# Gate-selection scratch moved from SBUF into a reserved PSUM bank, with the rotating bank ring shortened from seven to six

A Trainium2 kernel in raw Bass, reviewed for correctness before it was run.

## The reference

~~~python
import numpy as np
import jax
import jax.numpy as jnp
def _softmax(x, axis=-1):
    return jax.nn.softmax(x, axis=axis)
def _gelu(x):
    return jax.nn.gelu(x, approximate=True)
def _silu(x):
    return jax.nn.silu(x)
def _sigmoid(x):
    return jax.nn.sigmoid(x)
def _layernorm(x, axis=-1, eps=1e-05):
    m = jnp.mean(x, axis=axis, keepdims=True)
    v = jnp.var(x, axis=axis, keepdims=True)
    return (x - m) / jnp.sqrt(v + eps)
def _scatter_add(tgt, idx, src, axis=0):
    return tgt.at[idx].add(src)
def _segment_sum(src, seg, n):
    return jax.ops.segment_sum(src, seg, n)
kernel_name = 'mk_metaformer_d1_conv_nchw128_r2_545e35'
def setup_inputs(seed: int=0):
    np.random.seed(seed)
    _w = jnp.asarray
    def _rec_inputs():
        import jax
        import jax.numpy as jnp
        _gk = jax.random.key(seed)
        x = -0.000125 + 0.9999 * jax.random.normal(jax.random.fold_in(_gk, 1), (4, 64, 128, 128), jnp.float32)
        return x
    x = _rec_inputs()
    def _L0_conv_setup():
        import jax, jax.numpy as jnp
        import numpy as np
        def _conv1x1(x, W, b):
            return jnp.einsum('oc,bchw->bohw', W, x) + b[None, :, None, None]
        key = jax.random.key(seed)
        ks = jax.random.split(key, 9)
        B, Cin, H, W = (4, 64, 128, 128)
        Ck, Cv = (64, 64)
        s = 0.02
        return {'x': jax.random.normal(ks[0], (B, Cin, H, W), dtype=jnp.float32), 'Wk': jax.random.normal(ks[1], (Ck, Cin), dtype=jnp.float32) * s, 'bk': jax.random.normal(ks[2], (Ck,), dtype=jnp.float32) * s, 'Wq': jax.random.normal(ks[3], (Ck, Cin), dtype=jnp.float32) * s, 'bq': jax.random.normal(ks[4], (Ck,), dtype=jnp.float32) * s, 'Wv': jax.random.normal(ks[5], (Cv, Cin), dtype=jnp.float32) * s, 'bv': jax.random.normal(ks[6], (Cv,), dtype=jnp.float32) * s, 'Wr': jax.random.normal(ks[7], (Cin, Cv), dtype=jnp.float32) * s, 'br': jax.random.normal(ks[8], (Cin,), dtype=jnp.float32) * s, 'head_count': 8}
    _L0_conv_all = _L0_conv_setup()
    _L0_conv_in = {k: v for k, v in _L0_conv_all.items() if k in ('Wk', 'bk', 'Wq', 'bq', 'Wv', 'bv', 'Wr', 'br')}
    del _L0_conv_all
    def _L0_ffn_setup():
        import jax, jax.numpy as jnp
        import numpy as np
        B, N, D, C, E, K = (8, 4096, 64, 64, 8, 2)
        key = jax.random.key(seed)
        k0, k1, k2 = jax.random.split(key, 3)
        x = jax.random.normal(k0, (B, N, D), dtype=jnp.float32)
        router_w = jax.random.normal(k1, (D, E), dtype=jnp.float32) * 0.05
        router_b = jnp.zeros((E,), dtype=jnp.float32)
        expert_w = jax.random.normal(k2, (E, D, C), dtype=jnp.float32) * (1.0 / np.sqrt(D))
        expert_b = jnp.zeros((E, C), dtype=jnp.float32)
        return {'x': x, 'router_w': router_w, 'router_b': router_b, 'expert_w': expert_w, 'expert_b': expert_b}
    _L0_ffn_all = _L0_ffn_setup()
    _L0_ffn_in = {k: v for k, v in _L0_ffn_all.items() if k in ('router_w', 'router_b', 'expert_w', 'expert_b')}
    del _L0_ffn_all
    return {'x': x, 'L0_conv_Wk': _L0_conv_in['Wk'], 'L0_conv_bk': _L0_conv_in['bk'], 'L0_conv_Wq': _L0_conv_in['Wq'], 'L0_conv_bq': _L0_conv_in['bq'], 'L0_conv_Wv': _L0_conv_in['Wv'], 'L0_conv_bv': _L0_conv_in['bv'], 'L0_conv_Wr': _L0_conv_in['Wr'], 'L0_conv_br': _L0_conv_in['br'], 'L0_ffn_router_w': _L0_ffn_in['router_w'], 'L0_ffn_router_b': _L0_ffn_in['router_b'], 'L0_ffn_expert_w': _L0_ffn_in['expert_w'], 'L0_ffn_expert_b': _L0_ffn_in['expert_b']}
def reference(x, L0_conv_Wk, L0_conv_bk, L0_conv_Wq, L0_conv_bq, L0_conv_Wv, L0_conv_bv, L0_conv_Wr, L0_conv_br, L0_ffn_router_w, L0_ffn_router_b, L0_ffn_expert_w, L0_ffn_expert_b):
    import jax
    import jax.numpy as jnp
    def _L0_conv_ref(x, Wk, bk, Wq, bq, Wv, bv, Wr, br, head_count):
        import jax, jax.numpy as jnp
        import numpy as np
        def _conv1x1(x, W, b):
            return jnp.einsum('oc,bchw->bohw', W, x) + b[None, :, None, None]
        B, Cin, H, W = x.shape
        N = H * W
        Ck = Wk.shape[0]
        Cv = Wv.shape[0]
        hk = Ck // head_count
        hv = Cv // head_count
        k = jax.nn.relu(_conv1x1(x, Wk, bk).reshape(B, head_count, hk, N))
        q = jax.nn.relu(_conv1x1(x, Wq, bq).reshape(B, head_count, hk, N))
        v = _conv1x1(x, Wv, bv).reshape(B, head_count, hv, N)
        context = jnp.einsum('bhkn,bhvn->bhkv', k, v)
        attended = jnp.einsum('bhkv,bhkn->bhvn', context, q)
        agg = attended.reshape(B, Cv, H, W)
        return _conv1x1(agg, Wr, br)
    def _L0_ffn_ref(x, router_w, router_b, expert_w, expert_b):
        import jax, jax.numpy as jnp
        import numpy as np
        B, N, D, C, E, K = (8, 4096, 64, 64, 8, 2)
        router_probs = jax.nn.softmax(x @ router_w + router_b, axis=-1)
        top_p, top_i = jax.lax.top_k(router_probs, K)
        top_p = top_p / jnp.sum(top_p, axis=-1, keepdims=True)
        expert_out = jnp.einsum('bnd,edc->bnec', x, expert_w) + expert_b
        gathered = jnp.take_along_axis(expert_out, top_i[..., None], axis=2)
        return jnp.einsum('bnk,bnkc->bnc', top_p, gathered)
    def _gn(v, G=32, eps=1e-05):
        B_, C_, H_, W_ = v.shape
        g = v.reshape(B_, G, C_ // G, H_, W_)
        m = jnp.mean(g, axis=(2, 3, 4), keepdims=True)
        s = jnp.var(g, axis=(2, 3, 4), keepdims=True)
        return ((g - m) / jnp.sqrt(s + eps)).reshape(v.shape)
    def _ln_c(v, eps=1e-06):
        m = jnp.mean(v, axis=1, keepdims=True)
        s = jnp.var(v, axis=1, keepdims=True)
        return (v - m) / jnp.sqrt(s + eps)
    def _ln_t(v, eps=1e-05):
        m = jnp.mean(v, axis=-1, keepdims=True)
        s = jnp.var(v, axis=-1, keepdims=True)
        return (v - m) / jnp.sqrt(s + eps)
    def _to_tokens(v):
        B_, C_, H_, W_ = v.shape
        return v.reshape(B_, C_, H_ * W_).transpose(0, 2, 1)
    def _from_tokens(t, like):
        B_, C_, H_, W_ = like.shape
        return t.transpose(0, 2, 1).reshape(B_, C_, H_, W_)
    x = x + _L0_conv_ref(_ln_c(x), L0_conv_Wk, L0_conv_bk, L0_conv_Wq, L0_conv_bq, L0_conv_Wv, L0_conv_bv, L0_conv_Wr, L0_conv_br, 8)
    t = _to_tokens(x)
    t = t + _L0_ffn_ref(_ln_t(t), L0_ffn_router_w, L0_ffn_router_b, L0_ffn_expert_w, L0_ffn_expert_b)
    x = _from_tokens(t, x)
    return x
_drawn_inputs = setup_inputs
def setup_inputs(seed=0):
    import zlib
    import numpy as np
    out = dict(_drawn_inputs(seed))
    spreads = {'L0_ffn_router_b': (0.0, 0.1), 'L0_ffn_expert_b': (0.0, 0.295)}
    factors = {'L0_conv_br': 3.255}
    for name, (base, spread) in spreads.items():
        noise = np.random.default_rng([zlib.crc32(name.encode()), seed]).standard_normal(out[name].shape)
        drawn = base * np.exp(spread * noise) if base else spread * noise
        out[name] = jnp.asarray(drawn.astype(out[name].dtype))
    for name, factor in factors.items():
        out[name] = (out[name] * factor).astype(out[name].dtype)
    return out
~~~

## The kernel before

This version passed the check below.

Parts that the change does not touch are left out, as marked.

~~~python
from contextlib import ExitStack
import numpy as np
import concourse.bass as bass
from concourse import mybir
ALU = mybir.AluOpType
ACT = mybir.ActivationFunctionType
AX_X = mybir.AxisListType.X
F32 = mybir.dt.float32
F16 = mybir.dt.float16
BF16 = mybir.dt.bfloat16
P = 128
BATCH, C, HW = 4, 64, 128 * 128
HEADS = 8
E = 8
S = 2
U = 2
NT = 512
NJ = NT // P
NP = U * NT
SE = S * E
CHUNKS = E // 2 * S
KIND = 8
LO = 2.0 ** -11
EPS_CONV, EPS_FFN = 1e-6, 1e-5
BIG = 1e30
PAIRS = E // 2
W = 32
NLG = SE + 2 * S
PPB = HW // (S * NP)
GROUPS = BATCH * PPB
QG = 2 * U * NJ * S
QJ = 2 * U * NJ
SLOTS = 4
PER_SLOT = U * PAIRS // SLOTS
L_COLS, L_TURN, L_KEYS, L_AGAIN, L_ATTEND, L_ROUTE, L_GATES, L_TURN_GATES, L_EXPERTS = 1, 2, 3, 9, 11, 12, 14, 16, 17
STEPS = GROUPS + L_EXPERTS
ITERS = GROUPS * U * PAIRS
R_X, R_Q, R_X1, R_Z = 3, 8, 7, 4
def real(g):
    return 0 <= g < GROUPS
def folding(n, k):
    b, late = divmod(SLOTS * (n - L_ATTEND) + k + 2, SLOTS * PPB)
    return (b, late) if late < 4 and 0 <= b < BATCH else None
def iterations(n, k):
    i = PER_SLOT * (SLOTS * (n - L_EXPERTS) + k)
    return [j for j in range(i, i + PER_SLOT) if 0 <= j < ITERS]
def bank_uses():
    for n in range(STEPS):
        for k in range(SLOTS):
            if folding(n, k):
                yield "fold", *folding(n, k)
            if k == 0:
                if real(n - L_KEYS):
                    yield from (("keys", n - L_KEYS, s) for s in range(S))
                if real(n - L_COLS):
                    yield "stat_cols", n - L_COLS, 0
                if real(n - L_ROUTE - L_COLS):
                    yield "route_cols", n - L_ROUTE - L_COLS, 0
                if real(n - L_TURN):
                    yield from (("turned", n - L_TURN, u) for u in range(U))
            if k == 1:
                if real(n - L_KEYS):
                    yield "sums", n - L_KEYS, 0
                if real(n - L_TURN):
                    yield from (("back", n - L_TURN, u) for u in range(U))
            if k == 2:
                if real(n - L_ATTEND):
                    yield from (("attended", n - L_ATTEND, u) for u in range(U))
                if real(n - L_KEYS):
                    yield from (("queries", n - L_KEYS, s) for s in range(S))
            if k == 3:
                if real(n - L_TURN_GATES):
                    yield "gate_rows", n - L_TURN_GATES, 0
                if real(n):
                    yield "stat_rows", n, 0
                if real(n - L_ROUTE):
                    yield "route_rows", n - L_ROUTE, 0
            for i in iterations(n, k + 1):
                yield from (("spread", i, s) for s in range(S))
ROUND = 7
USE = {use: (i % ROUND, i // ROUND + 1) for i, use in enumerate(bank_uses())}
def constants():
    eye = np.eye(P, dtype=np.float32)
    half = np.arange(P) // C
    same = (half[:, None] == half[None, :]).astype(np.float32)
    centre = eye - same / C
    ch = np.arange(P) % C
    heads = (ch[:, None] // (C // HEADS) == ch[None, :] // (C // HEADS)).astype(np.float32)
    both = (ch[:, None] == ch[None, :]).astype(np.float32)
    kind, row_s, row_e = np.arange(P) // E % KIND, np.arange(P) // C, np.arange(P) % E
    parts = np.zeros((P, 3), np.float32)
    for j in range(3):
        parts[kind == 2 + j, j] = 1.0
        parts[kind == 5 + j, j] = LO
    first = np.broadcast_to(np.arange(E, 0, -1, dtype=np.float32), (P, E))
    means = np.zeros((P, 4, W), np.float32)
    for s in range(S):
        for k, col in enumerate((0, S, SE, SE + S)):
            means[half == s, k, col + s] = 1.0 / C
    bias_rows = np.zeros((P, P), np.float32)
    for r in range(P):
        if kind[r] >= 2:
            bias_rows[row_s[r] * E + row_e[r], r] = 1.0
    f32 = np.concatenate([eye, centre, same, heads, parts, first, means.reshape(P, 4 * W), bias_rows, both], axis=1)
    sel = np.zeros((P, PAIRS, P), np.float16)
    for p in range(PAIRS):
        for m in range(P):
            hit = row_e == 2 * p + m // C
            sel[hit & (kind == 0), p, m] = 1.0
            sel[hit & (kind == 1), p, m] = LO
    return np.ascontiguousarray(f32), sel.reshape(P, PAIRS * P), np.eye(P, dtype=np.float16)
def metaformer_block(nc, x, Wk, bk, Wq, bq, Wv, bv, Wr, br, router_w, router_b, expert_w, expert_b,
                     const32, const_sel, const_eye, out):
    x_t = x.rearrange("b c h w -> b c (h w)").rearrange("b c (s i n) -> b s c i n", s=S, n=NP)
    o_t = out.rearrange("b c h w -> b c (h w)").rearrange("b c (s i n) -> b s c i n", s=S, n=NT)
    with ExitStack() as ctx:
        def sb(name, shape, dt=F32):
            return ctx.enter_context(nc.sbuf_tensor(name, shape, dt))
        def sem(name):
            return ctx.enter_context(nc.semaphore(name))
# ... lines 121 to 139 left out
        ones16 = sb("ones16", [P, P], BF16)
        bq_col = sb("bq_col", [P, 1])
        br_col = sb("br_col", [P, 1])
        bv_row = sb("bv_row", [P, C])
        rb_row = sb("rb_row", [P, E])
        rw_nat = sb("rw_nat", [P, P])
        route_w = sb("route_w", [P, W])
        ew_nat = sb("ew_nat", [P, E // 2, C])
        ew = sb("ew", [P, E // 2, C])
        eb_in = sb("eb_in", [SE, P])
        eb_nat = sb("eb_nat", [P, P])
        eb_left = sb("eb_left", [P, 2, P])
        eb_part = sb("eb_part", [P, 3, P], BF16)
        eb_rows = sb("eb_rows", [P, P], BF16)
        xin = sb("xin", [P, R_X, NP])
        xsq = sb("xsq", [P, NP])
        stat_rows = sb("stat_rows", [P, U, P])
        xs = sb("xs", [P, U * NJ, 2 * S])
        xstat = sb("xstat", [P, 6, U * NJ * S])
        rstd = sb("rstd", [P, 2, U, NJ * S])
        xnT = sb("xnT", [P, 2, U, NJ, P + 2])
        xn = sb("xn", [P, 2, NP])
        keys = sb("keys", [P, S, NT])
        q = sb("q", [P, R_Q, S, NT])
        s_acc = sb("s_acc", [P, C + 2])
        sT_sb = sb("sT_sb", [C, P])
        ctx_sb = sb("ctx_sb", [P, C])
        ctxT_sb = sb("ctxT_sb", [C, P])
        att = sb("att", [P, P])
        x_again = sb("x_again", [P, 2, NP])
        x1 = sb("x1", [P, R_X1, NP])
        x1sq = sb("x1sq", [P, NP])
        route_rows = sb("route_rows", [P, U, P])
        lg = sb("lg", [P, 2, QJ, NLG])
        bstat = sb("bstat", [P, 5, QG])
        gstat = sb("gstat", [P, 6, QG])
        gl = sb("gl", [P, QG, E])
        gd = sb("gd", [P, 2, QG, E])
        gex = sb("gex", [P, QG, E])
        gk = sb("gk", [P, 2, QG, E])
        g2 = sb("g2", [P, QG, 2, E])
        gT = sb("gT", [P, QJ, P], F16)
        x1d = sb("x1d", [P, 2, S, NP])
        grows = sb("grows", [P, 2, NP], F16)
        gbs = sb("gbs", [P, R_Z, NT])
        z = sb("z", [P, S, R_Z, NT])
        osb = sb("osb", [P, 2, NP])
        bank = [ctx.enter_context(nc.psum_tensor(f"bank{i}", [P, NT], F32)) for i in range(8)]
        out_bank = bank[0]
        misc = bank[1:8]
        setup_bank = [bank[0], *misc[4:7]]
        identity_in = sem("identity_in")
        const_in = sem("const_in")
        cleared = sem("cleared")
        keys_in = sem("keys_in")
        weights_in = sem("weights_in")
        weights_by_pool = sem("weights_by_pool")
        set_dve = sem("set_dve")
        set_pe = sem("set_pe")
        set_pool = sem("set_pool")
        bias_spread = sem("bias_spread")
        bias_in = sem("bias_in")
        x_in = [sem(f"x_in{i}") for i in range(R_X)]
        x_again_in = [sem(f"x_again_in{i}") for i in range(2)]
        x1d_in = [sem(f"x1d_in{i}") for i in range(2)]
        stored = [sem(f"stored{i}") for i in range(2)]
        filled = [sem(f"filled{i}") for i in range(ROUND)]
        taken = [sem(f"taken{i}") for i in range(ROUND)]
        x_squared = sem("x_squared")
        xstat_dve = sem("xstat_dve")
        xstat_root = sem("xstat_root")
        x1_squared = sem("x1_squared")
        gate_dve = sem("gate_dve")
        dev_root = sem("dev_root")
        exp_done = sem("exp_done")
        high_done = sem("high_done")
        low_done = sem("low_done")
        z_pool = sem("z_pool")
        prod_done = sem("prod_done")
        out_done = sem("out_done")
        N_XSTAT, N_GATE = 7, 27
        N_SET_CLEAR, N_SET_KQ, N_SET_V, N_SET_KEYS, N_SET_DVE = 3, 9, 12, 15, 20
        N_SET_BIAS, N_SET_POOL = 4, 14
        N_KEYS_IN, N_LOADS, N_POOL_LOADS = S * 2 + 1, S * 2 + 2, S * 4 + 1
        def upto(eng, signal, n):
            if n > 0:
                eng.wait_ge(signal, n)
        def bank_of(use):
            return misc[USE[use][0]]
        def when_filled(eng, use):
            m, nth = USE[use]
            eng.wait_ge(filled[m], nth)
            return misc[m]
        def when_taken(eng, use):
            m, nth = USE[use]
            eng.wait_ge(taken[m], nth)
        def when_free(eng, use):
            m, nth = USE[use]
            upto(eng, taken[m], nth - 1)
            return misc[m]
        def filled_of(use):
            return filled[USE[use][0]]
        def taken_of(use):
            return taken[USE[use][0]]
        block = ctx.enter_context(nc.Block())
        @block.sync
        def _(sp):
# ... lines 247 to 277 left out
                load_x(g)
            sp.wait_ge(cleared, 1)
            for s in range(S):
                rows = slice(C * s, C * s + C)
                sp.dma_start(w_nat[rows, 0, rows], Wk).then_inc(keys_in, 16)
                sp.dma_start(w_nat[rows, 1, rows], Wq).then_inc(keys_in, 16)
            sp.dma_start(bk_row[0:1, 0, :], bk.rearrange("(a c) -> a c", a=1)).then_inc(keys_in, 16)
            for s in range(S):
                rows = slice(C * s, C * s + C)
                sp.dma_start(bq_col[rows, :], bq.rearrange("(c a) -> c a", a=1)).then_inc(weights_in, 16)
                sp.dma_start(br_col[rows, :], br.rearrange("(c a) -> c a", a=1)).then_inc(weights_in, 16)
            sp.dma_start(bv_row[:, :], bv.rearrange("(a c) -> a c", a=1).to_broadcast([P, C])).then_inc(weights_in, 16)
            sp.dma_start(rb_row[:, :], router_b.rearrange("(a c) -> a c", a=1).to_broadcast([P, E])
                         ).then_inc(weights_in, 16)
            sp.dma_start(sel[:, :, :].rearrange("p a b -> p (a b)"), const_sel).then_inc(const_in, 16)
            sp.dma_start(eye16[:, :], const_eye).then_inc(const_in, 16)
            for n in range(STEPS):
                if real(n - L_EXPERTS - 1):
                    store(n - L_EXPERTS - 1, 1)
                if n + 1 >= R_X and real(n + 1):
                    load_x(n + 1)
                if real(n - L_EXPERTS):
                    store(n - L_EXPERTS, 0)
                if real(n - L_AGAIN):
                    load_again(n - L_AGAIN)
                if real(n - L_EXPERTS + 2):
                    spread(n - L_EXPERTS + 2)
            store(GROUPS - 1, 1)
            for i in range(2):
                sp.wait_ge(stored[i], 16 * S * U * GROUPS // 2)
        def over_experts(a):
            return a.unsqueeze(2).to_broadcast([P, QG, E])
        def by_half(a):
            return a.rearrange("p (a s) e -> p a s e", s=S)
        gT_rows = gT[:, :, :].rearrange("p a (s k e) -> p (a s) k e", s=S, k=KIND)
        def gate_copies(kind, copies):
            return g2[:, :, kind, :].unsqueeze(2).to_broadcast([P, QG, copies, E])
        def iteration(i):
            g, k = divmod(i, U * PAIRS)
            return g, k // PAIRS, k % PAIRS
        def quad_in(n, k, phase):
            p, late = divmod(SLOTS * (n - L_GATES) + k - 1 - phase, 2 * SLOTS)
            return p if late == 0 and 0 <= p < GROUPS // 2 else None
        @block.gpsimd
        def _(pool):
            for tile in (w_nat, rw_nat, eb_in):
                pool.memset(tile[:], 0.0).then_inc(cleared, 1)
            pool.wait_ge(cleared, 3)
            for s in range(S):
                rows = slice(C * s, C * s + C)
                pool.dma_start(w_nat[0:C, 2, rows], Wv).then_inc(weights_by_pool, 16)
                pool.dma_start(rw_nat[rows, E * s:E * s + E], router_w).then_inc(weights_by_pool, 16)
                pool.dma_start(ew_nat[rows, :, :], expert_w.rearrange("(p a) d c -> a d p c", a=2)[s]
                               ).then_inc(weights_by_pool, 16)
                pool.dma_start(eb_in[E * s:E * s + E, rows], expert_b).then_inc(weights_by_pool, 16)
            pool.dma_start(w_nat[0:C, 3, 0:C], Wr).then_inc(weights_by_pool, 16)
            n_set = [0]
            def then(ins):
                n_set[0] += 1
                ins.then_inc(set_pool, 1)
                pool.wait_ge(set_pool, n_set[0])
            def square_x(g, u):
                if u == 0:
                    pool.wait_ge(x_in[g % R_X], 32 * (g // R_X + 1))
                    if g:
                        when_filled(pool, ("stat_rows", g - 1, 0))
                half = xin[:, g % R_X, u * NT:(u + 1) * NT]
                pool.tensor_tensor(xsq[:, u * NT:(u + 1) * NT], half, half, ALU.mult).then_inc(x_squared, 1)
            def product(i):
                g, u, j = iteration(i)
                if u == 0 and j == 0:
                    pool.wait_ge(x1d_in[g % 2], 64 * (g // 2 + 1))
                when_taken(pool, ("spread", i, 1))
                upto(pool, prod_done, S * (i - R_Z + 1))
                pool.tensor_tensor(z[:, 1, i % R_Z, :], gbs[:, i % R_Z, :], x1d[:, g % 2, 1, u * NT:(u + 1) * NT],
                                   ALU.mult).then_inc(z_pool, 1)
            for n in range(STEPS):
                for k in range(SLOTS):
# ... lines 356 to 360 left out
                if n == 1:
                    pool.wait_ge(keys_in, 16 * N_KEYS_IN)
                    then(pool.tensor_copy(bk_part[0:1, 0, :], bk_row[0:1, 0, :]))
                    then(pool.tensor_tensor(bk_row[0:1, 1, :], bk_row[0:1, 0, :], bk_part[0:1, 0, :], ALU.subtract))
                    then(pool.tensor_copy(bk_part[0:1, 1, :], bk_row[0:1, 1, :]))
                    then(pool.tensor_tensor(bk_row[0:1, 2, :], bk_row[0:1, 1, :], bk_part[0:1, 1, :], ALU.subtract))
                    assert n_set[0] == N_SET_BIAS
                if n == L_ATTEND:
                    pool.wait_ge(identity_in, 16)
                    pool.wait_ge(set_dve, N_SET_DVE)
                    then(pool.tensor_copy(eb_part[:, 0, :], eb_nat[:, :]))
                    then(pool.tensor_tensor(eb_left[:, 0, :], eb_nat[:, :], eb_part[:, 0, :], ALU.subtract))
                    then(pool.tensor_copy(eb_part[:, 1, :], eb_left[:, 0, :]))
                    then(pool.tensor_tensor(eb_left[:, 1, :], eb_left[:, 0, :], eb_part[:, 1, :], ALU.subtract))
                    then(pool.tensor_copy(eb_part[:, 2, :], eb_left[:, 1, :]))
                    then(pool.tensor_scalar(eb_left[:, 0, :], eb_part[:, 0, :], part_scale[:, 0:1], None, ALU.mult))
                    then(pool.tensor_scalar(eb_left[:, 1, :], eb_part[:, 1, :], part_scale[:, 1:2], None, ALU.mult))
                    then(pool.tensor_tensor(eb_left[:, 0, :], eb_left[:, 0, :], eb_left[:, 1, :], ALU.add))
                    then(pool.tensor_scalar(eb_left[:, 1, :], eb_part[:, 2, :], part_scale[:, 2:3], None, ALU.mult))
                    then(pool.tensor_tensor(eb_rows[:, :], eb_left[:, 0, :], eb_left[:, 1, :], ALU.add))
                    assert n_set[0] == N_SET_POOL
        @block.scalar
        def _(act):
# ... lines 384 to 400 left out
                        when_filled(act, ("keys", g - 2, s))
                nc.scalar.copy(xn[:, g % 2, u * NT:(u + 1) * NT], bank[:, :]).then_inc(taken_of(("back", g, u)), 1)
            def take_stat_rows(g):
                bank = when_filled(act, ("stat_rows", g, 0))
                nc.scalar.copy(stat_rows[:, :, :].rearrange("p u n -> p (u n)"), bank[:, 0:U * P]
                               ).then_inc(taken_of(("stat_rows", g, 0)), 1)
            def take_stat_cols(g):
                bank = when_filled(act, ("stat_cols", g, 0))
                upto(act, xstat_dve, g * N_XSTAT)
                nc.scalar.copy(xs[:, :, :], bank[:, 0:U * P].rearrange("p (a r) -> p a r", r=W)[:, :, 0:2 * S]
                               ).then_inc(taken_of(("stat_cols", g, 0)), 1)
            def root_x(g):
                act.wait_ge(xstat_dve, g * N_XSTAT + 4)
                nc.scalar.activation(xstat[:, 4, :], xstat[:, 3, :], ACT.Sqrt).then_inc(xstat_root, 1)
            def take_route_rows(g):
                bank = when_filled(act, ("route_rows", g, 0))
                nc.scalar.copy(route_rows[:, :, :].rearrange("p u n -> p (u n)"), bank[:, 0:U * P]
                               ).then_inc(taken_of(("route_rows", g, 0)), 1)
            def take_route_cols(g):
                bank = when_filled(act, ("route_cols", g, 0))
                upto(act, gate_dve, (g // 2 - 2) * N_GATE + 8)
                half = g % 2 * U * NJ
                nc.scalar.copy(lg[:, g // 2 % 2, half:half + U * NJ, :],
                               bank[:, 0:U * P].rearrange("p (a r) -> p a r", r=W)[:, :, 0:NLG]
                               ).then_inc(taken_of(("route_cols", g, 0)), 1)
            def square_x1(g, u):
                when_taken(act, ("attended", g, u))
                if g:
                    when_filled(act, ("route_rows", g - 1, 0))
                nc.scalar.activation(x1sq[:, u * NT:(u + 1) * NT], x1[:, g % R_X1, u * NT:(u + 1) * NT], ACT.Square
                                     ).then_inc(x1_squared, 1)
            def root_dev(p):
                act.wait_ge(gate_dve, p * N_GATE + 4)
                nc.scalar.activation(bstat[:, 4, :], bstat[:, 0, :], ACT.Sqrt).then_inc(dev_root, 1)
            def exponent(p):
                act.wait_ge(gate_dve, p * N_GATE + 16)
                nc.scalar.activation(gex[:, :, :], gd[:, 0], ACT.Exp).then_inc(exp_done, 1)
                nc.scalar.activation(gstat[:, 5, :], gstat[:, 2, :], ACT.Exp).then_inc(exp_done, 1)
            def high(p):
                act.wait_ge(gate_dve, p * N_GATE + 26)
                if p:
                    when_filled(act, ("gate_rows", 2 * p - 1, 0))
                for kind, k0, copies in ((0, 0, 1), (1, 2, 3)):
                    nc.scalar.copy(gT_rows[:, :, k0:k0 + copies, :], gate_copies(kind, copies)).then_inc(high_done, 1)
            def low(p):
                act.wait_ge(gate_dve, p * N_GATE + 27)
                for kind, k0, copies in ((0, 1, 1), (1, 5, 3)):
                    nc.scalar.activation(gT_rows[:, :, k0:k0 + copies, :], gate_copies(kind, copies), ACT.Copy,
                                         scale=1.0 / LO).then_inc(low_done, 1)
            def take_gate_rows(g):
                bank = when_filled(act, ("gate_rows", g, 0))
                upto(act, prod_done, (g - 1) * U * PAIRS * S)
                nc.scalar.copy(grows[:, g % 2, :], bank[:, :].bitcast(F16)).then_inc(taken_of(("gate_rows", g, 0)), 1)
            def copy_gates(i):
                bank = when_filled(act, ("spread", i, 1))
                upto(act, z_pool, i - R_Z + 1)
                nc.scalar.copy(gbs[:, i % R_Z, :], bank[:, :]).then_inc(taken_of(("spread", i, 1)), 1)
            gate_steps = {0: root_dev, 5: exponent, 7: high, 8: low}
            def spread_key_bias():
                act.wait_ge(set_pool, N_SET_BIAS)
                act.wait_ge(set_dve, N_SET_CLEAR)
                for k in range(3):
                    nc.scalar.copy(bk_wide[0:1, k, :, :],
                                   bk_row[0:1, k, :].unsqueeze(1).to_broadcast([1, NT // C, C])
                                   ).then_inc(bias_spread, 1)
                act.wait_ge(bias_spread, 3)
                for s in range(S):
                    for k in range(3):
                        act.dma_start(bk_rows[C * s + k:C * s + k + 1, :, :], bk_wide[0:1, k, :, :]
                                      ).then_inc(bias_in, 16)
                act.wait_ge(weights_in, 16 * N_LOADS)
            for n in range(STEPS):
                if n == L_TURN:
# ... lines 474 to 508 left out
        def _(dve):
# ... lines 510 to 515 left out
            def newton(out, root, variance, work):
                return [lambda: dve.scalar_tensor_tensor(work[0], root, -0.5, root, ALU.mult, ALU.mult),
                        lambda: dve.tensor_tensor(work[1], work[0], variance, ALU.mult),
                        lambda: dve.scalar_tensor_tensor(out, work[1], 1.5, root, ALU.add, ALU.mult)]
            def halves(a):
                return a.rearrange("p (a s) -> p a s", s=S)
            def x_deviations(g, k0, k1):
                own = g * N_XSTAT
                mean, square = xs[:, :, 0:S], xs[:, :, S:2 * S]
                steps = [
                    lambda: dve.scalar_tensor_tensor(halves(xstat[:, 0, :]), mean, -1.0, mean, ALU.mult, ALU.mult),
                    lambda: dve.tensor_tensor(halves(xstat[:, 1, :]), halves(xstat[:, 0, :]), square, ALU.add),
                    lambda: dve.tensor_scalar(xstat[:, 2, :], xstat[:, 1, :], 0.0, EPS_CONV, ALU.max, ALU.add),
                    lambda: dve.reciprocal(xstat[:, 3, :], xstat[:, 2, :]),
                    *newton(rstd[:, g % 2].rearrange("p u a -> p (u a)"), xstat[:, 4, :], xstat[:, 2, :],
                            (xstat[:, 5, :], xstat[:, 0, :]))]
# ... lines 532 to 540 left out
            def normalise(g, u):
# ... lines 542 to 545 left out
                dve.tensor_tensor(xnT[:, g % 2, u, :, 1:P + 1].rearrange("p j (s c) -> p j s c", s=S),
                                  bank[:, :].rearrange("p (j s c) -> p j s c", j=NJ, s=S),
                                  halves(rstd[:, g % 2, u, :]).unsqueeze(3).to_broadcast([P, NJ, S, C]), ALU.mult
                                  ).then_inc(taken_of(("turned", g, u)), 1)
            def add_sums(g):
# ... lines 551 to 553 left out
                else:
                    when_taken(dve, ("sums", g - 1, 0))
                    ins = dve.tensor_tensor(s_acc[:, :], bank[:, 0:C + 2], s_acc[:, :], ALU.add)
                ins.then_inc(taken_of(("sums", g, 0)), 1)
            def fold(b, k):
# ... lines 559 to 562 left out
                elif k == 1:
                    for rows, total in ((slice(0, C), 0), (slice(C, P), C + 1)):
                        ins = dve.scalar_tensor_tensor(ctx_sb[rows, :], bv_row[rows, :], s_acc[rows, total:total + 1],
                                                       bank[rows, 0:C], ALU.mult, ALU.add)
                elif k == 2:
                    ins = dve.tensor_tensor(ctxT_sb[:, :], bank[0:C, 0:P], same_head, ALU.mult)
                else:
                    if b:
                        for u in range(U):
                            when_filled(dve, ("attended", b * PPB - 1, u))
                    ins = dve.tensor_copy(att[:, :].rearrange("p (s c) -> p s c", s=S),
                                          bank[:, 0:C].unsqueeze(1).to_broadcast([P, S, C]))
                ins.then_inc(taken_of(use), 1)
            def residual(g, u):
                bank = when_filled(dve, ("attended", g, u))
                half = slice(u * NT, (u + 1) * NT)
                if u == 0:
                    dve.wait_ge(x_again_in[g % 2], 32 * (g // 2 + 1))
                    if g >= R_X1:
                        dve.wait_ge(out_done, (g - R_X1) * U + U)
                        dve.wait_ge(x1d_in[g % 2], 64 * ((g - R_X1) // 2 + 1))
                dve.scalar_tensor_tensor(x1[:, g % R_X1, half], bank[:, :], br_col[:, 0:1], x_again[:, g % 2, half],
                                         ALU.add, ALU.add).then_inc(taken_of(("attended", g, u)), 1)
            def gates(p, k0, k1):
                own = p * N_GATE
                half = p % 2
                mean, square = lg[:, half, :, SE:SE + S], lg[:, half, :, SE + S:SE + 2 * S]
                first = first_wins.unsqueeze(1).to_broadcast([P, QG, E])
                over_dev = over_experts(bstat[:, 3, :])
                def start():
                    for i in range(2):
                        when_taken(dve, ("route_cols", 2 * p + i, 0))
                    return dve.scalar_tensor_tensor(halves(bstat[:, 0, :]), mean, -1.0, mean, ALU.mult, ALU.mult)
                def rooted():
                    dve.wait_ge(dev_root, p + 1)
                    return dev[0]()
                def choose():
                    dve.wait_ge(exp_done, p * 2 + 2)
                    return dve.tensor_tensor(gl[:, :, :], gex[:, :, :], gk[:, 0], ALU.mult)
                def gate():
                    upto(dve, low_done, p * 2)
                    return dve.tensor_tensor(g2[:, :, 1, :], gl[:, :, :], over_experts(gstat[:, 4, :]), ALU.mult)
                def left():
                    dve.wait_ge(high_done, p * 2 + 2)
                    return dve.tensor_tensor(g2[:, :, :, :], g2[:, :, :, :], gT_rows[:, :, 0:3:2, :], ALU.subtract)
                def scale():
                    return dve.tensor_tensor(by_half(gl[:, :, :]),
                                             lg[:, half, :, 0:SE].rearrange("p a (s e) -> p a s e", s=S),
                                             by_half(over_dev), ALU.mult)
                def tied(j):
                    return lambda: dve.scalar_tensor_tensor(gk[:, j], gd[:, j], 0.0, first, ALU.is_ge, ALU.mult)
                def lowest(j):
                    return lambda: dve.tensor_reduce(gstat[:, 1, :], gk[:, j], AX_X, ALU.max)
                def mask(j):
                    return lambda: dve.tensor_tensor(gk[:, j], gk[:, j], over_experts(gstat[:, 1, :]), ALU.is_equal)
                dev = newton(bstat[:, 3, :], bstat[:, 4, :], bstat[:, 2, :], (bstat[:, 1, :], bstat[:, 0, :]))
                steps = [
                    start,
                    lambda: dve.tensor_tensor(halves(bstat[:, 1, :]), halves(bstat[:, 0, :]), square, ALU.add),
                    lambda: dve.tensor_scalar(bstat[:, 2, :], bstat[:, 1, :], 0.0, EPS_FFN, ALU.max, ALU.add),
                    lambda: dve.reciprocal(bstat[:, 0, :], bstat[:, 2, :]),
                    rooted, dev[1], dev[2],
                    scale,
                    lambda: dve.tensor_tensor(gl[:, :, :], gl[:, :, :],
                                              rb_row[:, :].unsqueeze(1).to_broadcast([P, QG, E]), ALU.add),
                    lambda: dve.tensor_reduce(gstat[:, 0, :], gl[:, :, :], AX_X, ALU.max),
                    lambda: dve.tensor_tensor(gd[:, 0], gl[:, :, :], over_experts(gstat[:, 0, :]), ALU.subtract),
                    tied(0), lowest(0), mask(0),
                    lambda: dve.scalar_tensor_tensor(gd[:, 1], gk[:, 0], -BIG, gd[:, 0], ALU.mult, ALU.add),
                    lambda: dve.tensor_reduce(gstat[:, 2, :], gd[:, 1], AX_X, ALU.max),
                    lambda: dve.tensor_tensor(gd[:, 1], gd[:, 1], over_experts(gstat[:, 2, :]), ALU.subtract),
                    tied(1), lowest(1), mask(1),
                    lambda: dve.tensor_tensor(gk[:, 0], gk[:, 0], gk[:, 1], ALU.add),
                    choose,
                    lambda: dve.tensor_scalar(gstat[:, 3, :], gstat[:, 5, :], 1.0, None, ALU.add),
                    lambda: dve.reciprocal(gstat[:, 4, :], gstat[:, 3, :]),
                    gate,
                    lambda: dve.tensor_tensor(g2[:, :, 0, :], g2[:, :, 1, :], over_dev, ALU.mult),
                    left]
                assert len(steps) == N_GATE
                for k in range(k0, k1):
                    if k:
                        dve.wait_ge(gate_dve, own + k)
                    steps[k]().then_inc(gate_dve, 1)
            gates_by_phase = {8: (26, 27), 0: (0, 4), 2: (4, 9), 3: (9, 12), 4: (12, 16), 6: (16, 20), 7: (20, 26)}
            def product(i):
                g, u, j = iteration(i)
                if u == 0 and j == 0:
                    dve.wait_ge(x1d_in[g % 2], 64 * (g // 2 + 1))
                bank = when_filled(dve, ("spread", i, 0))
                upto(dve, prod_done, S * (i - R_Z + 1))
                dve.tensor_tensor(z[:, 0, i % R_Z, :], bank[:, :], x1d[:, g % 2, 0, u * NT:(u + 1) * NT], ALU.mult
                                  ).then_inc(taken_of(("spread", i, 0)), 1)
            def result(g, u):
                t = g * U + u
                half = slice(u * NT, (u + 1) * NT)
                dve.wait_ge(prod_done, (t + 1) * CHUNKS)
                if g >= 2:
                    dve.wait_ge(stored[g % 2], 16 * S * U * (g // 2))
                dve.tensor_tensor(osb[:, g % 2, half], out_bank[:, :], x1[:, g % R_X1, half],
                                  ALU.add).then_inc(out_done, 1)
            def less_mean(k, rows, width):
                then(dve.tensor_reduce(w_mean[0:rows, k:k + 1], w_nat[0:rows, k, 0:width], AX_X, ALU.add))
                then(dve.tensor_scalar(w_mean[0:rows, k:k + 1], w_mean[0:rows, k:k + 1], -1.0 / C, None, ALU.mult))
                if k < 2:
                    then(dve.scalar_tensor_tensor(w_cen[:, k, :], same_half, w_mean[:, k:k + 1], w_nat[:, k, :],
                                                  ALU.mult, ALU.add))
                else:
                    then(dve.tensor_scalar(w_cen[0:C, k, :], w_nat[0:C, k, :], w_mean[0:C, k:k + 1], None, ALU.add))
            def set_weights():
                b0, b1, b2, b3 = setup_bank
                dve.wait_ge(identity_in, 16)
                dve.wait_ge(keys_in, 16 * N_KEYS_IN)
                less_mean(0, P, P)
# ... lines 677 to 684 left out
                for s in range(S):
                    rows = slice(C * s, C * s + C)
                    then(dve.tensor_copy(wq_4[rows, :].rearrange("p (u c) -> p u c", u=U),
                                         b0[rows, P + C * s:P + C * s + C].unsqueeze(1).to_broadcast([C, U, C])), False)
                assert n_set[0] == N_SET_KEYS
                dve.wait_ge(set_pe, 2)
                then(dve.tensor_copy(wvT[:, :], b3[:, 0:C]), False)
                then(dve.tensor_copy(wrT[0:C, :], b3[0:C, C:P]), False)
                then(dve.tensor_copy(ew[:, :, :].rearrange("p a c -> p (a c)"), b1[:, 0:E // 2 * C]), False)
                then(dve.tensor_tensor(route_w[:, :], b2[:, P:P + W], route_mean_w, ALU.add), False)
                then(dve.tensor_copy(eb_nat[:, :], b2[:, 0:P]))
                assert n_set[0] == N_SET_DVE
# ... lines 697 to 731 left out
        def _(pe):
# ... lines 733 to 877 left out
            def set_weights():
                b0, b1, b2, b3 = setup_bank
                pe.wait_ge(weights_in, 16 * N_LOADS)
                pe.wait_ge(weights_by_pool, 16 * N_POOL_LOADS)
# ... lines 882 to 936 left out
_INS = ['x', 'L0_conv_Wk', 'L0_conv_bk', 'L0_conv_Wq', 'L0_conv_bq', 'L0_conv_Wv', 'L0_conv_bv', 'L0_conv_Wr',
        'L0_conv_br', 'L0_ffn_router_w', 'L0_ffn_router_b', 'L0_ffn_expert_w', 'L0_ffn_expert_b']
_OUTS = [((BATCH, C, 128, 128), 'float32')]
def kernel(**inputs):
# ... lines 941 to 947 left out
    for name, a in [(n, inputs[n]) for n in _INS] + list(const.items()):
        a = _np.ascontiguousarray(a)
        arrays[f"in_{name}_dram"] = a
        args.append(nc.dram_tensor(f"in_{name}_dram", a.shape, _mybir.dt.from_np(a.dtype), kind="ExternalInput").ap())
    for i, (shape, dtype) in enumerate(_OUTS):
        dt = _mybir.dt.from_np(_np.dtype(dtype))
        args.append(nc.dram_tensor(f"out_{i}_dram", shape, dt, kind="ExternalOutput").ap())
    metaformer_block(nc, *args)
    r = _run(nc, [arrays], core_ids=[0])
    got = tuple(r.results[0][f"out_{i}_dram"] for i in range(len(_OUTS)))
    return got[0]
~~~

## The change

The routing and top-2 gate arithmetic keeps most of its working values in one PSUM bank instead of the SBUF tiles `gl`, `gd`, `g2` and half of `gk`, so many Vector instructions of the gate chain take one operand from PSUM and one from SBUF. Bank 7 is withdrawn from the rotating ring and split into `g_own` and `g_all`, which are reused in place through the 27 gate steps and end as the two gate kinds that ScalarE copies into `gT`. `ROUND` and `misc` shrink, and `setup_bank` shifts, to match. The arithmetic is meant to stay the same.

~~~diff
--- before.py
+++ after.py
@@ -76,9 +76,9 @@
                 if real(n - L_ROUTE):
                     yield "route_rows", n - L_ROUTE, 0
             for i in iterations(n, k + 1):
                 yield from (("spread", i, s) for s in range(S))
-ROUND = 7
+ROUND = 6
 USE = {use: (i % ROUND, i // ROUND + 1) for i, use in enumerate(bank_uses())}
 def constants():
     eye = np.eye(P, dtype=np.float32)
     half = np.arange(P) // C
@@ -172,23 +172,22 @@
         route_rows = sb("route_rows", [P, U, P])
         lg = sb("lg", [P, 2, QJ, NLG])
         bstat = sb("bstat", [P, 5, QG])
         gstat = sb("gstat", [P, 6, QG])
-        gl = sb("gl", [P, QG, E])
-        gd = sb("gd", [P, 2, QG, E])
         gex = sb("gex", [P, QG, E])
-        gk = sb("gk", [P, 2, QG, E])
-        g2 = sb("g2", [P, QG, 2, E])
+        gk = sb("gk", [P, QG, E])
         gT = sb("gT", [P, QJ, P], F16)
         x1d = sb("x1d", [P, 2, S, NP])
         grows = sb("grows", [P, 2, NP], F16)
         gbs = sb("gbs", [P, R_Z, NT])
         z = sb("z", [P, S, R_Z, NT])
         osb = sb("osb", [P, 2, NP])
         bank = [ctx.enter_context(nc.psum_tensor(f"bank{i}", [P, NT], F32)) for i in range(8)]
         out_bank = bank[0]
-        misc = bank[1:8]
-        setup_bank = [bank[0], *misc[4:7]]
+        misc = bank[1:7]
+        setup_bank = [bank[0], *misc[3:6]]
+        g2 = bank[7][:, :].rearrange("p (k a e) -> p k a e", k=2, e=E)
+        g_own, g_all = g2[:, 0], g2[:, 1]
         identity_in = sem("identity_in")
         const_in = sem("const_in")
         cleared = sem("cleared")
         keys_in = sem("keys_in")
@@ -310,9 +309,9 @@
         def by_half(a):
             return a.rearrange("p (a s) e -> p a s e", s=S)
         gT_rows = gT[:, :, :].rearrange("p a (s k e) -> p (a s) k e", s=S, k=KIND)
         def gate_copies(kind, copies):
-            return g2[:, :, kind, :].unsqueeze(2).to_broadcast([P, QG, copies, E])
+            return g2[:, kind].unsqueeze(2).to_broadcast([P, QG, copies, E])
         def iteration(i):
             g, k = divmod(i, U * PAIRS)
             return g, k // PAIRS, k % PAIRS
         def quad_in(n, k, phase):
@@ -433,9 +432,9 @@
                 act.wait_ge(gate_dve, p * N_GATE + 4)
                 nc.scalar.activation(bstat[:, 4, :], bstat[:, 0, :], ACT.Sqrt).then_inc(dev_root, 1)
             def exponent(p):
                 act.wait_ge(gate_dve, p * N_GATE + 16)
-                nc.scalar.activation(gex[:, :, :], gd[:, 0], ACT.Exp).then_inc(exp_done, 1)
+                nc.scalar.activation(gex[:, :, :], g_own, ACT.Exp).then_inc(exp_done, 1)
                 nc.scalar.activation(gstat[:, 5, :], gstat[:, 2, :], ACT.Exp).then_inc(exp_done, 1)
             def high(p):
                 act.wait_ge(gate_dve, p * N_GATE + 26)
                 if p:
@@ -597,48 +596,50 @@
                     dve.wait_ge(dev_root, p + 1)
                     return dev[0]()
                 def choose():
                     dve.wait_ge(exp_done, p * 2 + 2)
-                    return dve.tensor_tensor(gl[:, :, :], gex[:, :, :], gk[:, 0], ALU.mult)
+                    return dve.tensor_tensor(g_own, g_all, gex[:, :, :], ALU.mult)
                 def gate():
                     upto(dve, low_done, p * 2)
-                    return dve.tensor_tensor(g2[:, :, 1, :], gl[:, :, :], over_experts(gstat[:, 4, :]), ALU.mult)
+                    return dve.tensor_tensor(g_all, g_own, over_experts(gstat[:, 4, :]), ALU.mult)
                 def left():
                     dve.wait_ge(high_done, p * 2 + 2)
-                    return dve.tensor_tensor(g2[:, :, :, :], g2[:, :, :, :], gT_rows[:, :, 0:3:2, :], ALU.subtract)
+                    return dve.tensor_tensor(g2, g2, gT_rows[:, :, 0:3:2, :].rearrange("p a k e -> p k a e"),
+                                             ALU.subtract)
                 def scale():
-                    return dve.tensor_tensor(by_half(gl[:, :, :]),
+                    return dve.tensor_tensor(by_half(g_own),
                                              lg[:, half, :, 0:SE].rearrange("p a (s e) -> p a s e", s=S),
                                              by_half(over_dev), ALU.mult)
-                def tied(j):
-                    return lambda: dve.scalar_tensor_tensor(gk[:, j], gd[:, j], 0.0, first, ALU.is_ge, ALU.mult)
-                def lowest(j):
-                    return lambda: dve.tensor_reduce(gstat[:, 1, :], gk[:, j], AX_X, ALU.max)
-                def mask(j):
-                    return lambda: dve.tensor_tensor(gk[:, j], gk[:, j], over_experts(gstat[:, 1, :]), ALU.is_equal)
+                def tied(values):
+                    return lambda: dve.scalar_tensor_tensor(g_all, values, 0.0, first, ALU.is_ge, ALU.mult)
+                def most(values, k):
+                    return lambda: dve.tensor_reduce(gstat[:, k, :], values, AX_X, ALU.max)
+                def mask(out):
+                    return lambda: dve.tensor_tensor(out, g_all, over_experts(gstat[:, 1, :]), ALU.is_equal)
+                def less(values, k):
+                    return lambda: dve.tensor_tensor(values, values, over_experts(gstat[:, k, :]), ALU.subtract)
                 dev = newton(bstat[:, 3, :], bstat[:, 4, :], bstat[:, 2, :], (bstat[:, 1, :], bstat[:, 0, :]))
                 steps = [
                     start,
                     lambda: dve.tensor_tensor(halves(bstat[:, 1, :]), halves(bstat[:, 0, :]), square, ALU.add),
                     lambda: dve.tensor_scalar(bstat[:, 2, :], bstat[:, 1, :], 0.0, EPS_FFN, ALU.max, ALU.add),
                     lambda: dve.reciprocal(bstat[:, 0, :], bstat[:, 2, :]),
                     rooted, dev[1], dev[2],
                     scale,
-                    lambda: dve.tensor_tensor(gl[:, :, :], gl[:, :, :],
-                                              rb_row[:, :].unsqueeze(1).to_broadcast([P, QG, E]), ALU.add),
-                    lambda: dve.tensor_reduce(gstat[:, 0, :], gl[:, :, :], AX_X, ALU.max),
-                    lambda: dve.tensor_tensor(gd[:, 0], gl[:, :, :], over_experts(gstat[:, 0, :]), ALU.subtract),
-                    tied(0), lowest(0), mask(0),
-                    lambda: dve.scalar_tensor_tensor(gd[:, 1], gk[:, 0], -BIG, gd[:, 0], ALU.mult, ALU.add),
-                    lambda: dve.tensor_reduce(gstat[:, 2, :], gd[:, 1], AX_X, ALU.max),
-                    lambda: dve.tensor_tensor(gd[:, 1], gd[:, 1], over_experts(gstat[:, 2, :]), ALU.subtract),
-                    tied(1), lowest(1), mask(1),
-                    lambda: dve.tensor_tensor(gk[:, 0], gk[:, 0], gk[:, 1], ALU.add),
+                    lambda: dve.tensor_tensor(g_own, g_own, rb_row[:, :].unsqueeze(1).to_broadcast([P, QG, E]), ALU.add),
+                    most(g_own, 0),
+                    less(g_own, 0),
+                    tied(g_own), most(g_all, 1), mask(gk[:, :, :]),
+                    lambda: dve.scalar_tensor_tensor(g_all, gk[:, :, :], -BIG, g_own, ALU.mult, ALU.add),
+                    most(g_all, 2),
+                    less(g_all, 2),
+                    tied(g_all), most(g_all, 1), mask(g_all),
+                    lambda: dve.tensor_tensor(g_all, g_all, gk[:, :, :], ALU.add),
                     choose,
                     lambda: dve.tensor_scalar(gstat[:, 3, :], gstat[:, 5, :], 1.0, None, ALU.add),
                     lambda: dve.reciprocal(gstat[:, 4, :], gstat[:, 3, :]),
                     gate,
-                    lambda: dve.tensor_tensor(g2[:, :, 0, :], g2[:, :, 1, :], over_dev, ALU.mult),
+                    lambda: dve.tensor_tensor(g_own, g_all, over_dev, ALU.mult),
                     left]
                 assert len(steps) == N_GATE
                 for k in range(k0, k1):
                     if k:
~~~

## The check

The check is the build for the chip, then a run in the instruction-level simulator with its race detector on. The run must end, and the outputs must be finite and agree with the reference within bounds. The ways it can end:

A. it passes
B. a data race: two accesses to the same memory (SBUF, PSUM or DRAM) that nothing orders, a PSUM bank conflict among them
C. a semaphore race: a wait that different increments can meet, or an increment or clear that is not ordered with a wait and can change what the wait sees
D. deadlock or hang: instructions wait on each other for ever, whether the build finds the cycle, the simulator stops, or the run times out
E. NaN or inf turns up in an output or on the way
F. wrong values: finite, but they differ from the reference by more than the check allows
G. a read of memory that was never written or still holds another tile's data, or an access out of bounds
H. the build refuses the kernel: no space, an operand or instruction that the hardware rules do not allow, or a check of the builder such as low-precision accumulation
I. the chip stops the program with an error

## The review, before the run

**Shapes and layout.** QG = 2·2·4·2 = 32, so `p (k a e)` with k=2, e=8 gives 2·32·8 = 512 fp32, exactly one bank. `gate_copies` and the rearranged `gT_rows[:, :, 0:3:2, :]` keep kind 0 = gate × rstd and kind 1 = plain gate. Safe.

**PSUM operand rules.** Every rewritten Vector step has at most one PSUM tensor input: `choose` reads `g_all` with `gex`, the `-BIG` step reads `gk` with `g_own`, and `left` reads `g2` with `gT_rows`. All writes are fp32. GpSimd and PE never touch bank 7. Safe.

**Values.** `g_own` keeps logits minus max from step 10 until `choose` (step 21). `g_all` passes through tie ranks, masked values, second mask and mask sum in the old order. Each half is written before it is read. There are still 27 steps. Safe.

**`high` against `left`.** `high` waits for gate count 26, and `left` waits `high_done`. Ordered.

**`exponent` against steps 16–20.** ScalarE waits `p * N_GATE + 16` and reads `g_own`. DVE step 16, `less(g_all, 2)`, waits only for the same gate count, then reads and writes `g_all`. The first DVE wait on `exp_done` is in `choose`, step 21. Before the change, these were disjoint parts of an SBUF tile. Now they are two halves of one bank on all four quadrants. The Trainium skill's PSUM page says two engines in one bank and quadrant collide even on disjoint columns, reads included.

An indirect order could come from the ring or the products, so take p = 15.
- `quad_in` puts `exponent(15)` at slot (45, 2) and DVE steps 16–19 at (45, 3).
- Only spreads use the ring there: keys, turns, sums and attended have all ended.
- Slot (45, 1) holds iterations 228 and 229; slot (45, 2) holds 230 and 231.
- `product(231)` waits `prod_done` for iterations up to 227.
- The fill of spread (231, 0) needs the use six earlier, (228, 0), so on ScalarE it proves only `copy_gates(227)`, from slot (45, 0).
- So even if DVE runs both products before its gate steps, nothing visible proves that `exponent(15)` has finished.

**`low(p)` against `scale(p+1)`.** ScalarE's `low` reads all of `g2`. The next quad's step 7 writes `g_own`, which is the same bytes. The protecting wait, `upto(dve, low_done, p * 2)`, still sits in `gate`, step 24, where it fitted the old separate `g2`. `rooted` waits `dev_root`, but `gate_steps` lists `root_dev` (phase 0) before `low` (phase 8). If they are issued in that order, `root_dev(p+1)` runs before `low(p)` in their shared slot and proves nothing about it. The ring may order this pair in some quads. No direct wait does.

**Ring of six.** Slot (n, 0) has six non-spread uses besides a fold when everything is live, so the next first spread now needs `keys` 0 taken. Slot (n, 3) now needs `gate_rows` taken before its fourth spread fills. These are tighter than with seven. They hold if copies lead each slot and takes follow promptly, but the omitted loops leave a small deadlock chance.

**Setup banks.** `misc[3:6]` are first reached by uses 3, 4 and 5: `stat_cols` 1 and the two `turned` of group 0, all at n = 2. With seven banks `stat_cols` 1 was outside the setup set. It is safe if PE waits for `N_SET_DVE` before that point. The wait is in omitted code.

**Least trusted place.** The ScalarE reads of bank 7 in `exponent` and `low`, whose ordering waits on DVE still sit where the separate SBUF tiles needed them.

Chances: A 17%, B 71%, C 1%, D 5%, E 1%, F 2%, G 1%, H 1%, I 1%.

Forecast: B.

## The result

The version failed with a data race.

~~~text
PsumBankConflict: PSUM bank conflict (core 0): DVE READ(bank7) and the earlier Activation READ(bank7) both use PSUM bank 7, partitions 0-31, and nothing orders them: the earlier instruction is Activation instruction #150 and engine DVE is only synchronized with Activation instructions through #147. Two engines may not access one 2048-byte PSUM bank within the same 32-partition quadrant at the same time, reads included and whether or not their bytes overlap (here partitions 0-127 on Activation and 0-127 on DVE): the bank is one single-ported RAM per partition and the hardware does not arbitrate. On trn2 the NEFF runs to completion and NRT reports TRAINIUM_NC_ERROR_TYPE_PSUM_COLLISION (NRT_EXEC_COMPLETED_WITH_ERR, code 1004), a colliding read can return corrupted data and a colliding Activation or DVE write is mostly dropped; measured for every pairing of a PE write, an Activation read or write and a DVE read or write in one block, clean across quadrants and across banks. Order the two with a semaphore wait, or put them on different banks. (neuron-cc's scheduler fences such pairs, in a pass concourse does not run; Tile serializes the accesses to each PSUM bank.)
Prior Instruction I-2184 : ACT Activation wait:S[gate_dve]>=16 out=[dt.float32@gex_set:[[256, 128], [1, 256]]] in=[dt.float32@bank7_set:[[512, 128], [1, 256]], 0, 1, 0] func=ActivationFunctionType.Exp  update:S[exp_done]++1
Current Instruction I-4606 : DVE TensorTensor wait:S[gate_dve]>=16 out=[dt.float32@bank7_set+256:[[512, 128], [1, 256]]] in=[dt.float32@bank7_set+256:[[512, 128], [1, 256]], dt.float32@gstat_set+64:[[192, 128], [1, 32], [0, 8]]] op=AluOpType.subtract  update:S[gate_dve]++1
~~~

## The repair

A later version passed the same check. Against the failing version:

~~~diff
--- before.py
+++ after.py
@@ -593,51 +593,54 @@
                         when_taken(dve, ("route_cols", 2 * p + i, 0))
                     return dve.scalar_tensor_tensor(halves(bstat[:, 0, :]), mean, -1.0, mean, ALU.mult, ALU.mult)
                 def rooted():
                     dve.wait_ge(dev_root, p + 1)
                     return dev[0]()
                 def choose():
                     dve.wait_ge(exp_done, p * 2 + 2)
                     return dve.tensor_tensor(g_own, g_all, gex[:, :, :], ALU.mult)
                 def gate():
-                    upto(dve, low_done, p * 2)
                     return dve.tensor_tensor(g_all, g_own, over_experts(gstat[:, 4, :]), ALU.mult)
                 def left():
                     dve.wait_ge(high_done, p * 2 + 2)
                     return dve.tensor_tensor(g2, g2, gT_rows[:, :, 0:3:2, :].rearrange("p a k e -> p k a e"),
                                              ALU.subtract)
                 def scale():
+                    upto(dve, low_done, p * 2)
                     return dve.tensor_tensor(by_half(g_own),
                                              lg[:, half, :, 0:SE].rearrange("p a (s e) -> p a s e", s=S),
                                              by_half(over_dev), ALU.mult)
                 def tied(values):
                     return lambda: dve.scalar_tensor_tensor(g_all, values, 0.0, first, ALU.is_ge, ALU.mult)
                 def most(values, k):
                     return lambda: dve.tensor_reduce(gstat[:, k, :], values, AX_X, ALU.max)
                 def mask(out):
                     return lambda: dve.tensor_tensor(out, g_all, over_experts(gstat[:, 1, :]), ALU.is_equal)
                 def less(values, k):
                     return lambda: dve.tensor_tensor(values, values, over_experts(gstat[:, k, :]), ALU.subtract)
+                def less_second():
+                    dve.wait_ge(exp_done, p * 2 + 1)
+                    return less(g_all, 2)()
                 dev = newton(bstat[:, 3, :], bstat[:, 4, :], bstat[:, 2, :], (bstat[:, 1, :], bstat[:, 0, :]))
                 steps = [
                     start,
                     lambda: dve.tensor_tensor(halves(bstat[:, 1, :]), halves(bstat[:, 0, :]), square, ALU.add),
                     lambda: dve.tensor_scalar(bstat[:, 2, :], bstat[:, 1, :], 0.0, EPS_FFN, ALU.max, ALU.add),
                     lambda: dve.reciprocal(bstat[:, 0, :], bstat[:, 2, :]),
                     rooted, dev[1], dev[2],
                     scale,
                     lambda: dve.tensor_tensor(g_own, g_own, rb_row[:, :].unsqueeze(1).to_broadcast([P, QG, E]), ALU.add),
                     most(g_own, 0),
                     less(g_own, 0),
                     tied(g_own), most(g_all, 1), mask(gk[:, :, :]),
                     lambda: dve.scalar_tensor_tensor(g_all, gk[:, :, :], -BIG, g_own, ALU.mult, ALU.add),
                     most(g_all, 2),
-                    less(g_all, 2),
+                    less_second,
                     tied(g_all), most(g_all, 1), mask(g_all),
                     lambda: dve.tensor_tensor(g_all, g_all, gk[:, :, :], ALU.add),
                     choose,
                     lambda: dve.tensor_scalar(gstat[:, 3, :], gstat[:, 5, :], 1.0, None, ALU.add),
                     lambda: dve.reciprocal(gstat[:, 4, :], gstat[:, 3, :]),
                     gate,
                     lambda: dve.tensor_tensor(g_own, g_all, over_dev, ALU.mult),
                     left]
                 assert len(steps) == N_GATE
~~~

## Which parts matter

Each of these was run through the same check:

- only the part of the repair at lines 602 to 602 (from `upto(dve, low_done, p * 2)`) of the failing version: failed with a data race, as before
- only the part of the repair at lines 609 to 609 (from `return dve.tensor_tensor(by_half(g_own),`) of the failing version: failed with a data race, as before
- only the part of the repair at lines 620 to 620 (from `dev = newton(bstat[:, 3, :], bstat[:, 4, :], bstat[:, 2, :], (bstat[:,`) of the failing version: failed with a data race, as before
- the repair without its part at lines 602 to 602 (from `upto(dve, low_done, p * 2)`) of the failing version: passed the check
- the repair without its part at lines 609 to 609 (from `return dve.tensor_tensor(by_half(g_own),`) of the failing version: failed with a data race ("PsumBankConflict: PSUM bank conflict (core 0): DVE WRITE(bank7) and the earlier Activation READ(bank7) both use PSUM bank 7, partitions 0-31, and nothing orders them: the earlier instruction is Activation instruction #167 and engine DVE is only synchronized with Activation instructions through #165. Two engines may not access one 2048-byte PSUM bank within the same 32-partition quadrant at the same time, reads included and whether or not their bytes overlap (here partitions 0-127 on Activation and 0-127 on DVE): the bank is one single-ported RAM per part")
- the repair without its part at lines 634 to 634 (from `less(g_all, 2),`) of the failing version: failed with a data race, as before

## Why

**The fault.** `exponent(p)` on ScalarE waits `act.wait_ge(gate_dve, p * N_GATE + 16)`. Its first instruction then reads `g_own`, the first half of bank 7. Vector step 16, `less(g_all, 2),`, waits for the same count through `dve.wait_ge(gate_dve, own + k)`. It reads and writes `g_all`, the second half of the same bank. One increment, that of step 15, releases both engines. The first wait on `exp_done` in the Vector gate chain stands in `choose`, step 21.

The message fits this line by line. Both instructions show `wait:S[gate_dve]>=16`, and 0·27 + 16 = 16, so this is quad 0. The Activation reads `bank7_set` from offset 0 with 256 elements and function Exp. The Vector instruction is a subtract in place at `bank7_set+256`. The bytes are disjoint, but the bank and the partitions are the same.

Before the change the operands were `gd[:, 0]` and `gd[:, 1]`, two disjoint parts of an SBUF tile. No wait was needed there. Moving them into one bank turned a harmless overlap into a conflict, while the semaphore lines stayed where they were.

**A second fault of the same kind.** `low(p)` reads both halves of bank 7 after gate count 27. The next quad's first access to bank 7 is `scale`, step 7, which writes `g_own`. The only Vector wait on `low_done` in the printed code was in `gate`, step 24. That place fitted the old `g2`, whose first writer was step 24. It came too late for a bank first written at step 7.

**What the repair does.**
- `less_second` adds `dve.wait_ge(exp_done, p * 2 + 1)`. The count 2p + 1 is reached by the first Exp of quad p, the one that reads bank 7. The second Exp touches only `gstat` in SBUF, so `choose` can keep the wait for 2p + 2. Steps 17–20 follow step 16 on the Vector engine and are covered too.
- `upto(dve, low_done, p * 2)` in `scale` holds the new quad's `scale` and the steps after it back until both `low` copies of the previous quad are done.

Both are real waits on the instruction that reads the bank, so they cure the fault and do not merely silence the check.

**What the runs decide.** The repair without `less_second` in the step list fails as before. The repair without the wait in `scale` fails on a Vector write of bank 7 after an Activation read, numbers 167 against 165. So the wait in `less_second` is needed, and so is a wait on `low_done`; that the one in `gate` stands too late follows from the code, not from a run. The definition of `less_second` alone changes nothing, because nothing calls it. Deleting the old wait in `gate` is tidying: the repair passes without that deletion, and the deletion alone fails as before. The wait in `scale`, earlier on the same engine, already covers it.

The ring of six banks, `setup_bank` and the rewritten gate arithmetic are unchanged in the passing version, so they are not the cause.

**Not settled.** The second message is cut off before it names its instructions. That it is `low` against `scale` follows from the code and from the missing wait. The variant that showed it also lacked the wait in `gate`; the repair without the `scale` wait but with the `gate` wait kept was not run. Which wait had synchronised the Vector engine through Activation #147 cannot be told from the message and the printed lines. No run shows whether the two accesses overlap in time.

## On a chip

It can do harm on a chip if the accesses overlap: the Trainium skill's PSUM page says that two engines in one bank and quadrant collide even for reads of disjoint columns, that the run ends with status 1004, and that colliding reads mostly return wrong data. In the `low` and `scale` pair the bytes overlap as well, so by the code a late `low` could read the next quad's scaled logits. Whether the timing would bring either pair together was not run.

## The review in hindsight

The review was right, in letter and in place. The deciding step was to compare the two waits: ScalarE waits `p * N_GATE + 16`, Vector step 16 "waits only for the same gate count", and "The first DVE wait on `exp_done` is in `choose`, step 21". It then applied the rule by bank and not by byte. The tool reported exactly this pair, in quad 0 where the review's worked example was quad 15.

Its second suspicion, `low(p)` against `scale(p+1)`, fits the run without the `scale` wait, though that run also lacked the wait in `gate` and its message is cut off. The reason it gave is also the one the code supports: the wait still stood in `gate`, step 24.

One small slip: "Only spreads use the ring there" is not exact for n = 45. `bank_uses` also yields `gate_rows` for group 45 − 16 = 29 at k = 3. That use comes after both uses of iteration 231 in the ring, so the count back from (231, 0) to (228, 0) stands and the conclusion is not affected.

## What to carry to other kernels

When scratch moves from SBUF into PSUM, list every pair of engines that touches the new bank and look for a semaphore wait between them, even where the bytes are disjoint or both only read. Two instructions on different engines that wait for the same count are not ordered with each other by that wait. When separate tiles are merged into one reused buffer, check that each reuse wait stands before the first instruction that now touches the merged buffer; a wait that stood before the old tile's first write may come too late.
